# Two chained cross-attention layers in raw Bass: split-bf16 scores, column-packed value matmuls, and a hand-scheduled pipeline of 64 four-head units

A Trainium2 kernel in raw Bass, reviewed for correctness before it was run.

## The reference

~~~python
import numpy as np
import jax
import jax.numpy as jnp
def _softmax(x, axis=-1):
    return jax.nn.softmax(x, axis=axis)
def _gelu(x):
    return jax.nn.gelu(x, approximate=True)
def _silu(x):
    return jax.nn.silu(x)
def _sigmoid(x):
    return jax.nn.sigmoid(x)
def _layernorm(x, axis=-1, eps=1e-05):
    m = jnp.mean(x, axis=axis, keepdims=True)
    v = jnp.var(x, axis=axis, keepdims=True)
    return (x - m) / jnp.sqrt(v + eps)
def _scatter_add(tgt, idx, src, axis=0):
    return tgt.at[idx].add(src)
def _segment_sum(src, seg, n):
    return jax.ops.segment_sum(src, seg, n)
kernel_name = 'mk_xattn_seq_d2_seqx_r8_492f7a'
def setup_inputs(seed: int=0):
    np.random.seed(seed)
    _w = jnp.asarray
    def _rec_inputs():
        import jax
        import jax.numpy as jnp
        _rk = jax.random.key(seed)
        x = -0.0003929 + 0.9999 * jax.random.normal(jax.random.fold_in(_rk, 1), (4, 256, 512), jnp.float32)
        _lenS = 256 - jax.random.randint(jax.random.fold_in(_rk, 7), (4,), 0, max(1, 256 // 4) + 1, jnp.int32)
        _lenS2 = 1601 - jax.random.randint(jax.random.fold_in(_rk, 8), (4,), 0, max(1, 1601 // 4) + 1, jnp.int32)
        _ctx_4096P = jax.random.normal(jax.random.fold_in(_rk, 11), (4, 16, 512), jnp.float32)
        _ctx_4096c = jax.random.dirichlet(jax.random.fold_in(_rk, 511), 0.3 * jnp.ones((16,), jnp.float32), (4, 1601))
        _ctx_4096t = jnp.einsum('bsk,bkd->bsd', _ctx_4096c, _ctx_4096P)
        _ctx_4096t = _ctx_4096t * jax.lax.rsqrt(jnp.mean(jnp.square(_ctx_4096t)) + 1e-12) * 0.953939
        ctx_4096 = 2.81802e-05 + 1.00001 * (_ctx_4096t + 0.3 * jax.random.normal(jax.random.fold_in(_rk, 611), (4, 1601, 512), jnp.float32))
        _validS = jnp.arange(256)[None, :] < _lenS[:, None]
        _validS2 = jnp.arange(1601)[None, :] < _lenS2[:, None]
        _causal = jnp.tril(jnp.ones((256, 256), dtype=bool))
        mask_BxS2_ik0 = jnp.where(jnp.broadcast_to(_validS2[:, :], (4, 1601)), 0, 1).astype(jnp.int32)
        return (x, ctx_4096, mask_BxS2_ik0)
    x, ctx_4096, mask_BxS2_ik0 = _rec_inputs()
    def _L0_xattn_setup():
        import jax, jax.numpy as jnp
        import numpy as np
        H = 512
        NH = 32
        NKV = 8
        HD = H // NH
        R = 16
        SCALING = 32.0 / 16.0
        def _lora_linear(x, W, A, B):
            return x @ W + SCALING * (x @ A @ B)
        key = jax.random.key(seed)
        ks = jax.random.split(key, 16)
        d = {'hidden_states': jax.random.normal(ks[0], (4, 128, H), jnp.float32), 'traces': jax.random.normal(ks[1], (4, 128, H), jnp.float32), 'Wq': jax.random.normal(ks[2], (H, H), jnp.float32) * 0.02, 'Aq': jax.random.normal(ks[3], (H, R), jnp.float32) * 0.02, 'Bq': jax.random.normal(ks[4], (R, H), jnp.float32) * 0.02, 'Wk': jax.random.normal(ks[5], (H, NKV * HD), jnp.float32) * 0.02, 'Ak': jax.random.normal(ks[6], (H, R), jnp.float32) * 0.02, 'Bk': jax.random.normal(ks[7], (R, NKV * HD), jnp.float32) * 0.02, 'Wv': jax.random.normal(ks[8], (H, NKV * HD), jnp.float32) * 0.02, 'Av': jax.random.normal(ks[9], (H, R), jnp.float32) * 0.02, 'Bv': jax.random.normal(ks[10], (R, NKV * HD), jnp.float32) * 0.02, 'Wo': jax.random.normal(ks[11], (H, H), jnp.float32) * 0.02, 'Ao': jax.random.normal(ks[12], (H, R), jnp.float32) * 0.02, 'Bo': jax.random.normal(ks[13], (R, H), jnp.float32) * 0.02}
        return d
    _L0_xattn_all = _L0_xattn_setup()
    _L0_xattn_in = {k: v for k, v in _L0_xattn_all.items() if k in ('Wq', 'Aq', 'Bq', 'Wk', 'Ak', 'Bk', 'Wv', 'Av', 'Bv', 'Wo', 'Ao', 'Bo')}
    del _L0_xattn_all
    def _L1_xattn_setup():
        import jax, jax.numpy as jnp
        import numpy as np
        H = 512
        NH = 32
        HD = H // NH
        key = jax.random.key(seed)
        ks = jax.random.split(key, 12)
        B, L, V = (2, 128, 128)
        s = 1.0 / np.sqrt(H)
        return {'hidden_states': jax.random.normal(ks[0], (B, L, H), jnp.float32), 'vision_features': jax.random.normal(ks[1], (B, V, H), jnp.float32), 'attention_mask': jax.random.randint(ks[2], (B, V), 0, 2, jnp.int32), 'Wq': jax.random.normal(ks[3], (H, H), jnp.float32) * s, 'bq': jnp.zeros((H,), jnp.float32), 'Wk': jax.random.normal(ks[4], (H, H), jnp.float32) * s, 'bk': jnp.zeros((H,), jnp.float32), 'Wv': jax.random.normal(ks[5], (H, H), jnp.float32) * s, 'bv': jnp.zeros((H,), jnp.float32), 'Wo': jax.random.normal(ks[6], (H, H), jnp.float32) * s, 'bo': jnp.zeros((H,), jnp.float32), 'ln_g': jnp.ones((H,), jnp.float32), 'ln_b': jnp.zeros((H,), jnp.float32)}
    _L1_xattn_all = _L1_xattn_setup()
    _L1_xattn_in = {k: v for k, v in _L1_xattn_all.items() if k in ('Wq', 'bq', 'Wk', 'bk', 'Wv', 'bv', 'Wo', 'bo', 'ln_g', 'ln_b')}
    del _L1_xattn_all
    return {'x': x, 'ctx_4096': ctx_4096, 'mask_BxS2_ik0': mask_BxS2_ik0, 'L0_xattn_Wq': _L0_xattn_in['Wq'], 'L0_xattn_Aq': _L0_xattn_in['Aq'], 'L0_xattn_Bq': _L0_xattn_in['Bq'], 'L0_xattn_Wk': _L0_xattn_in['Wk'], 'L0_xattn_Ak': _L0_xattn_in['Ak'], 'L0_xattn_Bk': _L0_xattn_in['Bk'], 'L0_xattn_Wv': _L0_xattn_in['Wv'], 'L0_xattn_Av': _L0_xattn_in['Av'], 'L0_xattn_Bv': _L0_xattn_in['Bv'], 'L0_xattn_Wo': _L0_xattn_in['Wo'], 'L0_xattn_Ao': _L0_xattn_in['Ao'], 'L0_xattn_Bo': _L0_xattn_in['Bo'], 'L1_xattn_Wq': _L1_xattn_in['Wq'], 'L1_xattn_bq': _L1_xattn_in['bq'], 'L1_xattn_Wk': _L1_xattn_in['Wk'], 'L1_xattn_bk': _L1_xattn_in['bk'], 'L1_xattn_Wv': _L1_xattn_in['Wv'], 'L1_xattn_bv': _L1_xattn_in['bv'], 'L1_xattn_Wo': _L1_xattn_in['Wo'], 'L1_xattn_bo': _L1_xattn_in['bo'], 'L1_xattn_ln_g': _L1_xattn_in['ln_g'], 'L1_xattn_ln_b': _L1_xattn_in['ln_b']}
def reference(x, ctx_4096, mask_BxS2_ik0, L0_xattn_Wq, L0_xattn_Aq, L0_xattn_Bq, L0_xattn_Wk, L0_xattn_Ak, L0_xattn_Bk, L0_xattn_Wv, L0_xattn_Av, L0_xattn_Bv, L0_xattn_Wo, L0_xattn_Ao, L0_xattn_Bo, L1_xattn_Wq, L1_xattn_bq, L1_xattn_Wk, L1_xattn_bk, L1_xattn_Wv, L1_xattn_bv, L1_xattn_Wo, L1_xattn_bo, L1_xattn_ln_g, L1_xattn_ln_b):
    import jax
    import jax.numpy as jnp
    def _L0_xattn_ref(hidden_states, traces, Wq, Aq, Bq, Wk, Ak, Bk, Wv, Av, Bv, Wo, Ao, Bo):
        import jax, jax.numpy as jnp
        import numpy as np
        H = 512
        NH = 32
        NKV = 8
        HD = H // NH
        R = 16
        SCALING = 32.0 / 16.0
        def _lora_linear(x, W, A, B):
            return x @ W + SCALING * (x @ A @ B)
        bsz, q_len, _ = hidden_states.shape
        t_len = traces.shape[1]
        groups = NH // NKV
        q = _lora_linear(hidden_states, Wq, Aq, Bq).reshape(bsz, q_len, NH, HD)
        q = jnp.transpose(q, (0, 2, 1, 3))
        k = _lora_linear(traces, Wk, Ak, Bk).reshape(bsz, t_len, NKV, HD)
        v = _lora_linear(traces, Wv, Av, Bv).reshape(bsz, t_len, NKV, HD)
        k = jnp.transpose(k, (0, 2, 1, 3))
        v = jnp.transpose(v, (0, 2, 1, 3))
        k = jnp.repeat(k, groups, axis=1)
        v = jnp.repeat(v, groups, axis=1)
        scores = jnp.einsum('bhqd,bhtd->bhqt', q, k) / jnp.sqrt(jnp.asarray(HD, q.dtype))
        attn = jax.nn.softmax(scores, axis=-1)
        context = jnp.einsum('bhqt,bhtd->bhqd', attn, v)
        context = jnp.transpose(context, (0, 2, 1, 3)).reshape(bsz, q_len, H)
        out = _lora_linear(context, Wo, Ao, Bo)
        return hidden_states + out
    def _L1_xattn_ref(hidden_states, vision_features, attention_mask, Wq, bq, Wk, bk, Wv, bv, Wo, bo, ln_g, ln_b):
        import jax, jax.numpy as jnp
        import numpy as np
        H = 512
        NH = 32
        HD = H // NH
        B, L, _ = hidden_states.shape
        Vn = vision_features.shape[1]
        Q = (hidden_states @ Wq.T + bq).reshape(B, L, NH, HD)
        K = (vision_features @ Wk.T + bk).reshape(B, Vn, NH, HD)
        Vv = (vision_features @ Wv.T + bv).reshape(B, Vn, NH, HD)
        scores = jnp.einsum('blhd,bvhd->bhlv', Q, K) / np.sqrt(HD).astype(np.float32)
        mask = (attention_mask != 0)[:, None, None, :]
        scores = jnp.where(mask, scores, -jnp.inf)
        attn = jax.nn.softmax(scores, axis=-1)
        ctx = jnp.einsum('bhlv,bvhd->blhd', attn, Vv).reshape(B, L, H)
        attn_out = ctx @ Wo.T + bo
        x = hidden_states + attn_out
        mu = jnp.mean(x, axis=-1, keepdims=True)
        var = jnp.mean(jnp.square(x - mu), axis=-1, keepdims=True)
        return (x - mu) / jnp.sqrt(var + 1e-05) * ln_g + ln_b
    x = _L0_xattn_ref(x, ctx_4096, L0_xattn_Wq, L0_xattn_Aq, L0_xattn_Bq, L0_xattn_Wk, L0_xattn_Ak, L0_xattn_Bk, L0_xattn_Wv, L0_xattn_Av, L0_xattn_Bv, L0_xattn_Wo, L0_xattn_Ao, L0_xattn_Bo)
    x = _L1_xattn_ref(x, ctx_4096, mask_BxS2_ik0, L1_xattn_Wq, L1_xattn_bq, L1_xattn_Wk, L1_xattn_bk, L1_xattn_Wv, L1_xattn_bv, L1_xattn_Wo, L1_xattn_bo, L1_xattn_ln_g, L1_xattn_ln_b)
    return x
_drawn_inputs = setup_inputs
def setup_inputs(seed=0):
    import zlib
    import numpy as np
    out = dict(_drawn_inputs(seed))
    spreads = {'L1_xattn_bq': (0.0, 0.422),
     'L1_xattn_bk': (0.0, 0.8),
     'L1_xattn_bv': (0.0, 0.1),
     'L1_xattn_bo': (0.0, 0.1),
     'L1_xattn_ln_g': (1.0, 0.2),
     'L1_xattn_ln_b': (0.0, 0.1)}
    factors = {'L0_xattn_Wq': 8.0,
     'L0_xattn_Aq': 8.0,
     'L0_xattn_Bq': 8.0,
     'L0_xattn_Wk': 8.0,
     'L0_xattn_Ak': 8.0,
     'L0_xattn_Bk': 8.0,
     'L0_xattn_Av': 3.667,
     'L0_xattn_Bv': 3.395,
     'L0_xattn_Ao': 3.808,
     'L0_xattn_Bo': 3.964}
    for name, (base, spread) in spreads.items():
        noise = np.random.default_rng([zlib.crc32(name.encode()), seed]).standard_normal(out[name].shape)
        drawn = base * np.exp(spread * noise) if base else spread * noise
        out[name] = jnp.asarray(drawn.astype(out[name].dtype))
    for name, factor in factors.items():
        out[name] = (out[name] * factor).astype(out[name].dtype)
    return out
~~~

## The kernel

A first version; none has passed the check yet.

The kernel runs a LoRA grouped-query cross-attention and then a masked cross-attention with LayerNorm, as 64 units of four query heads each. Scores come from three-way bf16 splits of q and k stacked along the contraction. The row maximum and the mask enter as extra contraction rows, so the exponential needs no per-query bias. Side work (projections, output projections, transposes, next-batch loads) is cut into small tasks and spread over the 13 key tiles of each unit. Value matmuls trail the scores by two tiles, and explicit semaphores order everything.

~~~python
import concourse.bass as bass
import concourse.mybir as mybir
from concourse.alu_op_type import AluOpType as ALU
from contextlib import ExitStack
F32, BF16, I32 = mybir.dt.float32, mybir.dt.bfloat16, mybir.dt.int32
ACT = mybir.ActivationFunctionType
AX = mybir.AxisListType
class Signal:
    def __init__(self, sem):
        self.sem, self.value = sem, 0
    def next(self, by=1):
        self.value += by
        return self.value
class Queue:
    def __init__(self):
        self.steps, self.reached = [], {}
    def wait(self, mark):
        if mark is None:
            return
        signal, value = mark
        if value > self.reached.get(signal, 0):
            self.reached[signal] = value
            self.steps.append(lambda e: e.wait_ge(signal.sem, value))
    def do(self, make, signal=None, by=1):
        if signal is None:
            self.steps.append(make)
            return None
        self.steps.append(lambda e: make(e).then_inc(signal.sem, by))
        return signal, signal.next(by)
    def play(self, engine):
        for step in self.steps:
            step(engine)
def cross_attention_pair(nc, x, xT, ctxT, mask, w0, w1, out):
    B, S, H = x.shape
    T = ctxT.shape[2]
    P = 128
    HD = 16
    NH = H // HD
    NKV = w0["Wk"].shape[1] // HD
    RANK = w0["AqT"].shape[0]
    LORA = 32.0 / RANK
    KT = H // P
    QT = S // P
    GH = 4
    UB = NH // GH
    L0 = B * UB
    UNITS = 2 * L0
    TT = 124
    NT = -(-T // TT)
    CT = 4
    CW = CT * TT
    NC = -(-T // CW)
    MW = -(-T // 4)
    NM = -(-T // MW)
    ROWS = QT * GH
    CHUNKS = ROWS * NM
    KPARTS = (0, 0, 0, 1, 1, 2)
    QPARTS = (0, 1, 2, 0, 1, 0)
    MROW = 6 * HD
    KMAX, KEXP = MROW + 1, MROW + 3
    VW = HD + 1
    VCOLS = 8 * VW + 15
    NEG = -1.0e30
    SCALE = HD ** -0.5
    EPS = 1e-5
    LEAD = 10
    LAG = 2
    def tile(i):
        return i * TT, min(TT, T - i * TT)
    ctx = ExitStack()
    with ctx:
        def sb(name, shape, dt=F32):
            return ctx.enter_context(nc.sbuf_tensor(name, shape, dt))
        def sig(name):
            return Signal(ctx.enter_context(nc.semaphore(name)))
        ctx_sb = sb("ctx_sb", [P, KT, T])
        k_stack = sb("k_stack", [KEXP, 12, T], BF16)
        k_parts = sb("k_parts", [P, 3, T], BF16)
        full = sb("full", [P, 2, CW])
        rest = sb("rest", [P, 2, CW])
        v_sb = sb("v_sb", [P, 2, NT, VCOLS])
        p_sb = sb("p_sb", [P, 6, 512])
        wq = sb("wq", [P, KT, H])
        wo = sb("wo", [P, KT, H])
        wk0 = sb("wk0", [P, KT, NKV * HD])
        wv0 = sb("wv0", [P, KT, NKV * HD])
        wk1 = sb("wk1", [P, KT, H])
        wv1 = sb("wv1", [P, KT, H])
        x_sb = sb("x_sb", [P, B * QT, H])
        xt_sb = sb("xt_sb", [P, 2, KT, S])
        q_parts = sb("q_parts", [P, 2, 3, S], BF16)
        q_stack = sb("q_stack", [KEXP, 4, GH, S], BF16)
        o_sb = sb("o_sb", [P, 2, S])
        att = sb("att", [P, QT, H])
        att_t = sb("att_t", [P, KT, S])
        row_bias = sb("row_bias", [P, 4, H])
        col_bias = sb("col_bias", [P, 2, KT])
        ident = sb("ident", [P, P])
        valid_rows = sb("valid_rows", [NT, B, TT])
        valid = sb("valid", [TT, B, NT])
        neg_row = sb("neg_row", [B, T], BF16)
        chunk_max = sb("chunk_max", [P, 2, ROWS, NM])
        neg_max = sb("neg_max", [P, 2, ROWS])
        max_parts = sb("max_parts", [ROWS, 2, 2, P], BF16)
        recip = sb("recip", [P, 2, QT, GH])
        stats = sb("stats", [P, QT, 6])
        moments = sb("moments", [P, QT, 2])
        rstd = sb("rstd", [P, QT])
        lora_a = att_t[0:RANK, :, :].rearrange("p k s -> p (k s)")
        lora_b = att[0:RANK, :, :].rearrange("p q h -> p (q h)")
        mask_rows = p_sb[0:B, 0:4, :].rearrange("p a n -> p (a n)")[:, 0:T].bitcast(I32)
        mask_tiles = p_sb[0:NT, 4:6, :].rearrange("p a n -> p (a n)")[:, 0:B * TT].bitcast(I32)\
            .rearrange("p (b t) -> p b t", b=B)
        score_bank = [ctx.enter_context(nc.psum_tensor(f"score{i}", [P, 512], F32)) for i in range(3)]
        max_bank = [ctx.enter_context(nc.psum_tensor(f"max{i}", [P, 512], F32)) for i in range(2)]
        value_bank = ctx.enter_context(nc.psum_tensor("value", [P, 512], F32))
        work_bank = [ctx.enter_context(nc.psum_tensor(f"work{i}", [P, 512], F32)) for i in range(2)]
        s_const = sig("s_const")
        s_scores = sig("s_scores")
        s_exp = sig("s_exp")
        s_rows = sig("s_rows")
        s_chunk = sig("s_chunk")
        s_value = sig("s_value")
        s_work = sig("s_work")
        s_act = sig("s_act")
        s_dve = sig("s_dve")
        s_split = sig("s_split")
        s_ones = sig("s_ones")
        s_w = {n: sig(f"s_w_{n}") for n in ("lora_a", "lora_b", "wq", "wk0", "wv0", "wo", "wk1", "wv1",
                                            "wq1", "wo1", "rows", "cols", "mask", "x")}
        s_ctx = [sig(f"s_ctx{c}") for c in range(NC)]
        s_xt = [sig(f"s_xt{i}") for i in range(2)]
        s_kst = [sig(f"s_kst{i}") for i in range(3)]
        s_qst = [sig(f"s_qst{i}") for i in range(4)]
        s_mst = [sig(f"s_mst{i}") for i in range(4)]
        s_out = sig("s_out")
        pe, act, dve, pool, sp = Queue(), Queue(), Queue(), Queue(), Queue()
        def load(dst, src, signal):
            return sp.do(lambda e: e.dma_start(dst, src), signal, 16)
        work_free = [None, None]
        work_turn = [0]
        later = []
        filling = [False]
        def work():
            assert not filling[0]
            n = work_turn[0] % 2
            work_turn[0] += 1
            for entry in [x for x in later if x[0] == n]:
                later.remove(entry)
                entry[1]()
            pe.wait(work_free[n])
            return n, work_bank[n]
        def flush():
            while later:
                later.pop(0)[1]()
        def const(make):
            mark = pool.do(make, s_const)
            pool.wait(mark)
            return mark
        const(lambda e: e.memset(ident[:, :], 0.0))
        ident_done = const(lambda e: e.affine_select(
            out=ident[:, :], in_=ident[:, :], compare_op=ALU.not_equal, fill=1.0, base=0,
            pattern=[[-1, P]], channel_multiplier=1))
        tiles_zero = dve.do(lambda e: e.memset(mask_tiles, 0), s_dve)
        const(lambda e: e.memset(q_stack[MROW:KEXP, :, :, :], 1.0))
        for g in range(3):
            const(lambda e, g=g: e.memset(k_stack[MROW:KEXP, 4 * g:4 * g + 4, :], 1.0))
            stack_ones = const(lambda e, g=g: e.memset(k_stack[MROW:KMAX, 4 * g:4 * g + 4, :], 0.0))
        for s in range(2):
            const(lambda e, s=s: e.memset(v_sb[:, s, :, 8 * VW:VCOLS], 0.0))
            v_const = const(lambda e, s=s: e.memset(v_sb[:, s, :, HD:8 * VW:VW], 1.0))
        def by_tile(w):
            return w.rearrange("(k p) n -> p k n", p=P)
        ctx_loaded = [None] * NC
        ctx_read = [None] * NC
        def load_ctx(b, c):
            lo, hi = c * CW, min(T, (c + 1) * CW)
            sp.wait(ctx_read[c])
            ctx_loaded[c] = load(ctx_sb[:, :, lo:hi], ctxT[b].rearrange("(k p) t -> p k t", p=P)[:, :, lo:hi],
                                 s_ctx[c])
        xt_ready = [None, None]
        xt_read = [None, None]
        def load_xt(b):
            s = b % 2
            sp.wait(xt_read[s])
            xt_ready[s] = load(xt_sb[:, s, :, :], xT[b].rearrange("(k p) s -> p k s", p=P), s_xt[s])
        offsets, widths = {}, {"k": NKV * HD, "v": NKV * HD, "q": H, "o": H}
        a_loaded = {}
        weights = {"k": (wk0, "Wk", "wk0"), "q": (wq, "Wq", "wq"), "v": (wv0, "Wv", "wv0"), "o": (wo, "Wo", "wo")}
        w_loaded, w_ready = {}, {}
        def load_w(name, dst, src):
            w_loaded[name] = load(dst[:, :, :], by_tile(src), s_w[name])
        lora_read = [None]
        def load_lora(n):
            sp.wait(lora_read[0])
            a = load(lora_a[:, 0:H], w0[f"A{n}T"], s_w["lora_a"])
            b = load(lora_b[:, 0:widths[n]], w0[f"B{n}"], s_w["lora_b"])
            a_loaded[n] = (a, b)
        def fold_lora(n):
            dst, _, name = weights[n]
            for mark in (*a_loaded[n], w_loaded[name]):
                pe.wait(mark)
                dve.wait(mark)
            for k in range(KT):
                i, bank = work()
                full_mark = pe.do(lambda e, k=k, bank=bank: e.matmul(
                    bank[:, 0:widths[n]], lora_a[:, k * P:(k + 1) * P], lora_b[:, 0:widths[n]],
                    start=True, stop=True), s_work)
                dve.wait(full_mark)
                work_free[i] = dve.do(lambda e, k=k, bank=bank: e.scalar_tensor_tensor(
                    out=dst[:, k, :], in0=bank[:, 0:widths[n]], scalar=LORA, in1=dst[:, k, :],
                    op0=ALU.mult, op1=ALU.add), s_dve)
                w_ready[name] = work_free[i]
            lora_read[0] = full_mark
        load_lora("k")
        load_w("wk0", wk0, w0["Wk"])
        load_ctx(0, 0)
        load_w("wq", wq, w0["Wq"])
        for c in range(1, NC):
            load_ctx(0, c)
        load_xt(0)
        load_w("wv0", wv0, w0["Wv"])
        sp.wait(tiles_zero)
        for b in range(B):
            load(mask_rows[b:b + 1, :], mask[b:b + 1, :], s_w["mask"])
            load(mask_tiles[0:NT - 1, b, :], mask[b, 0:(NT - 1) * TT].rearrange("(i t) -> i t", t=TT),
                 s_w["mask"])
            mask_loaded = load(mask_tiles[NT - 1:NT, b, 0:T - (NT - 1) * TT], mask[b:b + 1, (NT - 1) * TT:T],
                               s_w["mask"])
        dve.wait(mask_loaded)
        neg_done = dve.do(lambda e: e.tensor_scalar(neg_row[:, :], mask_rows, 0.0, NEG, ALU.is_equal,
                                                    ALU.mult), s_dve)
        valid_done = dve.do(lambda e: e.tensor_scalar(valid_rows[:, :, :], mask_tiles, 0.0, None,
                                                      ALU.not_equal), s_dve)
        p_free = [valid_done] * 6
        def turn_mask():
            i, bank = work()
            pe.wait(valid_done)
            pe.wait(ident_done)
            for b in range(B):
                mark = pe.do(lambda e, b=b: e.transpose(bank[0:TT, b * NT:(b + 1) * NT], valid_rows[:, b, :],
                                                        ident[0:NT, 0:NT]), s_work)
            dve.wait(mark)
            work_free[i] = dve.do(lambda e: e.tensor_copy(
                valid[:, :, :], bank[0:TT, 0:B * NT].rearrange("p (b i) -> p b i", b=B)), s_dve)
            return work_free[i]
        full_free = [None, None]
        split_turn = [0]
        def split(mark, bank, i, n, dst, bias, dst_free, done):
            s = split_turn[0] % 2
            split_turn[0] += 1
            act.wait(mark)
            act.wait(full_free[s])
            for m in dst_free:
                act.wait(m)
            act.do(lambda e: e.activation(full[:, s, 0:n], bank[:, 0:n], ACT.Identity, bias=bias), s_act)
            work_free[i] = act.do(lambda e: e.activation(dst[:, 0, :], bank[:, 0:n], ACT.Identity,
                                                         bias=bias), s_act)
            pool.wait(work_free[i])
            for m in dst_free:
                pool.wait(m)
            pool.do(lambda e: e.tensor_tensor(rest[:, s, 0:n], full[:, s, 0:n], dst[:, 0, :], ALU.subtract),
                    s_split)
            mid = pool.do(lambda e: e.tensor_tensor(dst[:, 1, :], full[:, s, 0:n], dst[:, 0, :],
                                                    ALU.subtract), s_split)
            pool.wait(mid)
            full_free[s] = pool.do(lambda e: e.tensor_tensor(dst[:, 2, :], rest[:, s, 0:n], dst[:, 1, :],
                                                             ALU.subtract), s_split)
            done(full_free[s])
        k_parts_ready = [None]
        k_parts_read = [None]
        v_ready = [None, None]
        v_read = [None, None]
        q_parts_ready = [None, None]
        q_parts_read = [None, None]
        def product(box, lhs, rhs, m, n, k, first_waits=(), off=0):
            if k == 0:
                box["i"], box["bank"] = work()
            filling[0] = k < KT - 1
            for mark in first_waits:
                pe.wait(mark)
            bank = box["bank"]
            make = lambda e: e.matmul(bank[0:m, off:off + n], lhs, rhs, start=(k == 0), stop=(k == KT - 1))
            return pe.do(make, s_work if k == KT - 1 else None)
        def k_tasks(layer, col):
            w = wk1 if layer else wk0
            tasks = []
            for c in range(NC):
                lo, hi = c * CW, min(T, (c + 1) * CW)
                box = {}
                for k in range(KT):
                    def task(c=c, k=k, lo=lo, hi=hi, box=box):
                        mark = product(box, w[:, k, col * P:(col + 1) * P], ctx_sb[:, k, lo:hi], P, hi - lo, k,
                                       (ctx_loaded[c], w_loaded["wk1"] if layer else w_ready["wk0"]))
                        if k == KT - 1:
                            ctx_read[c] = mark
                            bias = col_bias[:, 1, col:col + 1] if layer else 0.0
                            def reader():
                                if layer:
                                    act.wait(w_loaded["cols"])
                                split(mark, box["bank"], box["i"], hi - lo, k_parts[:, :, lo:hi], bias,
                                      (k_parts_read[0],), lambda m: k_parts_ready.__setitem__(0, m))
                            later.append((box["i"], reader))
                    tasks.append(task)
            return tasks
        def q_tasks(layer, b, pair):
            tasks = []
            box, slot = {}, pair % 2
            for k in range(KT):
                def task(k=k):
                    mark = product(box, wq[:, k, pair % (UB // 2) * P:(pair % (UB // 2) + 1) * P],
                                   xt_sb[:, b % 2, k, :], P, S, k,
                                   (xt_ready[b % 2], w_loaded["wq1"] if layer else w_ready["wq"]))
                    if k == KT - 1:
                        xt_read[b % 2] = mark
                        col = pair % (UB // 2)
                        bias = col_bias[:, 0, col:col + 1] if layer else 0.0
                        def reader():
                            if layer:
                                act.wait(w_loaded["cols"])
                            split(mark, box["bank"], box["i"], S, q_parts[:, slot, :, :], bias,
                                  (q_parts_read[slot],), lambda m: q_parts_ready.__setitem__(slot, m))
                        later.append((box["i"], reader))
                tasks.append(task)
            return tasks
        def v_tasks(layer, b, col, slot):
            w = wv1 if layer else wv0
            tasks = []
            if layer:
                def ones_task():
                    pool.wait(v_read[slot])
                    pool.wait(valid_t)
                    pool.wait(v_const)
                    ones = pool.do(lambda e: e.tensor_copy(
                        v_sb[0:TT, slot, :, HD:8 * VW:VW],
                        valid[:, b, :].rearrange("p (i o) -> p i o", o=1).broadcast_to([TT, NT, 8])), s_ones)
                    v_ones[slot] = ones
                tasks.append(ones_task)
            for i in range(NT):
                t0, tn = tile(i)
                c = i // CT
                box = {}
                for k in range(KT):
                    def task(i=i, k=k, t0=t0, tn=tn, c=c, box=box):
                        mark = product(box, ctx_sb[:, k, t0:t0 + tn], w[:, k, col * P:(col + 1) * P], tn, P, k,
                                       (ctx_loaded[c], w_loaded["wv1"] if layer else w_ready["wv0"]))
                        if k == KT - 1:
                            ctx_read[c] = mark
                            def reader():
                                act.wait(mark)
                                act.wait(v_read[slot])
                                act.wait(v_const)
                                dst = v_sb[0:tn, slot, i, 0:8 * VW].rearrange("p (h e) -> p h e", e=VW)
                                src = box["bank"][0:tn, 0:P].rearrange("p (h d) -> p h d", d=HD)
                                if layer:
                                    act.wait(valid_t)
                                    make = lambda e: e.activation(dst[:, :, 0:HD], src, ACT.Copy,
                                                                  scale=valid[0:tn, b, i:i + 1])
                                else:
                                    make = lambda e: e.activation(dst[:, :, 0:HD], src, ACT.Copy)
                                work_free[box["i"]] = v_ready[slot] = act.do(make, s_act)
                            later.append((box["i"], reader))
                    tasks.append(task)
            return tasks
        v_ones = [v_const, v_const]
        x_ready = [None] * (B * QT)
        def turn_x_tasks(b):
            tasks = []
            for q in range(QT):
                def task(q=q):
                    i, bank = work()
                    pe.wait(x_ready[b * QT + q])
                    for k in range(KT):
                        mark = pe.do(lambda e, k=k: e.transpose(
                            bank[:, k * P:(k + 1) * P], x_sb[:, b * QT + q, k * P:(k + 1) * P], ident[:, :]),
                            s_work if k == KT - 1 else None)
                    def reader():
                        act.wait(mark)
                        act.wait(xt_read[b % 2])
                        work_free[i] = xt_ready[b % 2] = act.do(lambda e: e.activation(
                            xt_sb[:, b % 2, :, q * P:(q + 1) * P],
                            bank[:, :].rearrange("p (k s) -> p k s", k=KT), ACT.Copy), s_act)
                    later.append((i, reader))
                tasks.append(task)
            return tasks
        k_slot_ready = [None] * 3
        k_slot_read = [None] * 3
        q_slot_ready = [None] * 4
        q_slot_read = [None] * 4
        m_slot_ready = [None] * 4
        m_unit = [None] * 4
        def k_place(u):
            if u < L0:
                return (u // 4) % 3, u % 4
            return (L0 // 4 + u - L0) % 3, 0
        def stack(u):
            g, _ = k_place(u)
            if u >= L0 or u % 4 == 0:
                half = 64 * (u % 2 if u >= L0 else (u // 4) % 2)
                sp.wait(k_parts_ready[0])
                sp.wait(stack_ones)
                for mark in k_slot_read[g] or ():
                    sp.wait(mark)
                for r, part in enumerate(KPARTS):
                    for h in range(4):
                        mark = load(k_stack[r * HD:(r + 1) * HD, 4 * g + h, :],
                                    k_parts[half + h * HD:half + (h + 1) * HD, part, :], s_kst[g])
                k_parts_read[0] = mark
                if u >= L0:
                    b = (u - L0) // UB
                    sp.wait(neg_done)
                    for h in range(4):
                        mark = load(k_stack[MROW:KMAX, 4 * g + h, :], neg_row[b:b + 1, :], s_kst[g])
                    k_parts_read[0] = mark
                k_slot_ready[g] = mark
            s, pair = u % 4, u // 2
            sp.wait(q_parts_ready[pair % 2])
            for mark in q_slot_read[s] or ():
                sp.wait(mark)
            for r, part in enumerate(QPARTS):
                for h in range(4):
                    row = 64 * (u % 2) + h * HD
                    mark = load(q_stack[r * HD:(r + 1) * HD, s, h, :],
                                q_parts[row:row + HD, pair % 2, part, :], s_qst[s])
            q_parts_read[pair % 2] = q_slot_ready[s] = mark
        max_free = [None, None]
        neg_max_read = [None, None]
        max_parts_read = [None, None]
        max_turn = [0]
        def max_chunk():
            n = max_turn[0]
            u, at = n // CHUNKS, n % CHUNKS
            if u >= UNITS:
                return
            max_turn[0] += 1
            row, c = at // NM, at % NM
            q, h = row // GH, row % GH
            g, first = k_place(u)
            head = 4 * g + (first if u < L0 else h)
            lo, hi = c * MW, min(T, (c + 1) * MW)
            pe.wait(max_free[n % 2])
            pe.wait(k_slot_ready[g])
            pe.wait(q_slot_ready[u % 4])
            bank = max_bank[n % 2]
            mark = pe.do(lambda e: e.matmul(bank[:, 0:hi - lo], q_stack[0:KMAX, u % 4, h, q * P:(q + 1) * P],
                                            k_stack[0:KMAX, head, lo:hi], start=True, stop=True), s_rows)
            dve.wait(mark)
            if at == 0:
                dve.wait(neg_max_read[u % 2])
            max_free[n % 2] = dve.do(lambda e: e.tensor_reduce(
                chunk_max[:, u % 2, row, c:c + 1], bank[:, 0:hi - lo], AX.X, ALU.max), s_chunk)
            if at == CHUNKS - 1:
                dve.wait(max_free[n % 2])
                neg = dve.do(lambda e: e.tensor_reduce(neg_max[:, u % 2, :], chunk_max[:, u % 2, :, :], AX.X,
                                                       ALU.max, negate=True), s_dve)
                turns.append(lambda: max_rows(u, neg))
        turns = []
        def turn_all():
            while turns and not filling[0]:
                turns.pop(0)()
        def max_rows(u, neg):
            i, bank = work()
            pe.wait(neg)
            pe.wait(ident_done)
            mark = pe.do(lambda e: e.transpose(bank[0:ROWS, 0:P], neg_max[:, u % 2, :], ident[:, :]), s_work)
            neg_max_read[u % 2] = mark
            def reader():
                dve.wait(mark)
                dve.wait(max_parts_read[u % 2])
                high = dve.do(lambda e: e.tensor_copy(max_parts[:, u % 2, 0, :], bank[0:ROWS, 0:P]), s_dve)
                dve.wait(high)
                work_free[i] = dve.do(lambda e: e.tensor_tensor(
                    max_parts[:, u % 2, 1, :], bank[0:ROWS, 0:P], max_parts[:, u % 2, 0, :], ALU.subtract),
                    s_dve)
                sp.wait(work_free[i])
                for m in q_slot_read[u % 4] or ():
                    sp.wait(m)
                for q in range(QT):
                    for part in range(2):
                        m = load(q_stack[KMAX + part:KMAX + part + 1, u % 4, :, q * P:(q + 1) * P],
                                 max_parts[q * GH:(q + 1) * GH, u % 2, part, :], s_mst[u % 4])
                m_slot_ready[u % 4] = max_parts_read[u % 2] = m
                m_unit[u % 4] = u
            later.append((i, reader))
        score_free = [None] * 3
        half_turn = [0]
        value_free = [None]
        exp_done = {}
        def scores(u, i, half):
            n = half_turn[0]
            half_turn[0] += 1
            t0, tn = tile(i)
            g, first = k_place(u)
            s = u % 4
            bank, place = score_bank[n % 3], n % 6
            assert m_unit[s] == u, (u, i, m_unit, max_turn, len(turns), len(later))
            pe.wait(score_free[n % 3])
            pe.wait(k_slot_ready[g])
            pe.wait(q_slot_ready[s])
            pe.wait(m_slot_ready[s])
            if u < L0:
                mark = pe.do(lambda e: e.matmul(
                    bank[0:tn, :], k_stack[0:KEXP, 4 * g + first, t0:t0 + tn],
                    q_stack[0:KEXP, s, 2 * half:2 * half + 2, :].rearrange("p h q -> p (h q)"),
                    start=True, stop=True), s_scores)
            else:
                for j in range(2):
                    h = 2 * half + j
                    mark = pe.do(lambda e, j=j, h=h: e.matmul(
                        bank[0:tn, j * S:(j + 1) * S], k_stack[0:KEXP, 4 * g + h, t0:t0 + tn],
                        q_stack[0:KEXP, s, h, :], start=True, stop=True), s_scores if j else None)
            if i == NT - 1 and half == 1:
                q_slot_read[s] = (mark,)
                if u >= L0 or u % 4 == 3:
                    k_slot_read[g] = (mark, )
            act.wait(mark)
            act.wait(p_free[place])
            score_free[n % 3] = act.do(lambda e: e.activation(
                p_sb[0:tn, place, :], bank[0:tn, :], ACT.Exp, scale=SCALE), s_exp)
            exp_done[u, i, half] = score_free[n % 3], place
        def values(u, i):
            t0, tn = tile(i)
            slot = (u // UB) % 2 if u < L0 else ((u - L0) // 2) % 2
            if i == 0:
                pe.wait(value_free[0])
                pe.wait(v_ready[slot])
                pe.wait(v_ones[slot])
            places = []
            for half in range(2):
                mark, place = exp_done.pop((u, i, half))
                pe.wait(mark)
                places.append(place)
            for j in range(GH):
                head = u % UB if u < L0 else 4 * (u % 2) + j
                done = pe.do(lambda e, j=j, head=head: e.matmul(
                    value_bank[32 * j:32 * j + 32, 0:S], v_sb[0:tn, slot, i, head * VW:head * VW + 32],
                    p_sb[0:tn, places[j // 2], j % 2 * S:(j % 2 + 1) * S], start=(i == 0),
                    stop=(i == NT - 1)), s_value if j == GH - 1 else None)
            for place in places:
                p_free[place] = done
            if i == NT - 1:
                v_read[slot] = done
                finish(u, done)
        o_read = [None, None]
        recip_turn = [0]
        att_ready = [None]
        att_read = [None]
        def finish(u, done):
            s = u % 2
            dve.wait(done)
            dve.wait(o_read[s])
            value_free[0] = dve.do(lambda e: e.tensor_copy(o_sb[:, s, :], value_bank[:, 0:S]), s_dve)
            copied = value_free[0]
            h0 = GH * (u % UB)
            def turn():
                i, bank = work()
                pe.wait(copied)
                for q in range(QT):
                    mark = pe.do(lambda e, q=q: e.transpose(bank[:, q * P:(q + 1) * P],
                                                            o_sb[:, s, q * P:(q + 1) * P], ident[:, :]), s_work)
                o_read[s] = mark
                view = bank[:, 0:QT * P].rearrange("p (q h e) -> p q h e", q=QT, h=GH)
                def reader():
                    dve.wait(mark)
                    dve.wait(att_read[0])
                    inv = dve.do(lambda e: e.reciprocal(recip[:, s, :, :], view[:, :, :, HD]), s_dve)
                    dve.wait(inv)
                    for q in range(QT):
                        m = dve.do(lambda e, q=q: e.tensor_tensor(
                            att[:, q, h0 * HD:(h0 + GH) * HD].rearrange("p (h d) -> p h d", h=GH),
                            view[:, q, :, 0:HD],
                            recip[:, s, q, :].rearrange("p (h o) -> p h o", o=1).broadcast_to([P, GH, HD]),
                            ALU.mult), s_dve)
                    work_free[i] = att_ready[0] = m
                later.append((i, reader))
            turns.append(turn)
        att_t_ready = [None] * QT
        att_t_read = [None]
        def out_tasks(layer, b):
            tasks = []
            ready = [None]
            def first():
                ready[0] = att_ready[0]
                if layer:
                    dve.wait(att_ready[0])
                    dve.wait(w_loaded["rows"])
                    for q in range(QT):
                        ready[0] = dve.do(lambda e, q=q: e.tensor_tensor(
                            att[:, q, :], att[:, q, :], row_bias[:, 0, :], ALU.add), s_dve)
            tasks.append(first)
            for q in range(QT):
                def task(q=q):
                    i, bank = work()
                    pe.wait(ready[0])
                    for k in range(KT):
                        mark = pe.do(lambda e, k=k: e.transpose(
                            bank[:, k * P:(k + 1) * P], att[:, q, k * P:(k + 1) * P], ident[:, :]),
                            s_work if k == KT - 1 else None)
                    att_read[0] = mark
                    def reader():
                        act.wait(mark)
                        act.wait(att_t_read[0])
                        work_free[i] = att_t_ready[q] = act.do(lambda e: e.activation(
                            att_t[:, :, q * P:(q + 1) * P], bank[:, :].rearrange("p (k s) -> p k s", k=KT),
                            ACT.Copy), s_act)
                    later.append((i, reader))
                tasks.append(task)
            for q in range(QT):
                box = {}
                for k in range(KT):
                    def task(q=q, k=k, box=box):
                        mark = product(box, att_t[:, k, q * P:(q + 1) * P], wo[:, k, :], P, H, k,
                                       (att_t_ready[q], w_loaded["wo1"] if layer else w_ready["wo"]))
                        if k < KT - 1:
                            return
                        wo_read[0] = mark
                        if q == QT - 1:
                            att_t_read[0] = mark
                        later.append((box["i"], lambda: (norm if layer else add)(b, q, mark, box)))
                    tasks.append(task)
            return tasks
        wo_read = [None]
        def add(b, q, mark, box):
            row, bank = b * QT + q, box["bank"]
            dve.wait(mark)
            dve.wait(x_loaded)
            work_free[box["i"]] = x_ready[row] = dve.do(lambda e: e.tensor_tensor(
                x_sb[:, row, :], bank[:, :], x_sb[:, row, :], ALU.add), s_dve)
        def norm(b, q, mark, box):
            row, bank = b * QT + q, box["bank"]
            y = x_sb[:, row, :]
            def step(make):
                m = dve.do(make, s_dve)
                dve.wait(m)
                return m
            dve.wait(mark)
            dve.wait(x_ready[row])
            work_free[box["i"]] = step(lambda e: e.tensor_tensor(y, bank[:, :], y, ALU.add))
            step(lambda e: e.tensor_tensor(y, y, row_bias[:, 1, :], ALU.add))
            step(lambda e: e.bn_stats(stats[:, q, :], y))
            step(lambda e: e.bn_aggr(moments[:, q, :], stats[:, q, :]))
            m = step(lambda e: e.tensor_scalar(rstd[:, q:q + 1], moments[:, q, 1:2], EPS, None, ALU.add))
            act.wait(m)
            root = act.do(lambda e: e.activation(rstd[:, q:q + 1], rstd[:, q:q + 1], ACT.Sqrt), s_act)
            dve.wait(root)
            step(lambda e: e.reciprocal(rstd[:, q:q + 1], rstd[:, q:q + 1]))
            step(lambda e: e.tensor_scalar(y, y, moments[:, q, 0:1], rstd[:, q:q + 1], ALU.subtract, ALU.mult))
            step(lambda e: e.tensor_tensor(y, y, row_bias[:, 2, :], ALU.mult))
            m = step(lambda e: e.tensor_tensor(y, y, row_bias[:, 3, :], ALU.add))
            sp.wait(m)
            load(out[b, q * P:(q + 1) * P, :], y, s_out)
        def run(tasks):
            for t in tasks:
                t()
            flush()
        fold_lora("k")
        run(k_tasks(0, 0))
        load_lora("q")
        fold_lora("q")
        run(q_tasks(0, 0, 0))
        stack(0)
        run(q_tasks(0, 0, 1))
        stack(1)
        load_lora("v")
        fold_lora("v")
        valid_t = turn_mask()
        load_w("wo", wo, w0["Wo"])
        load_lora("o")
        load_w("wk1", wk1, w1["Wk"])
        load_w("wv1", wv1, w1["Wv"])
        x_loaded = load(x_sb[:, :, :], x.rearrange("b (q p) h -> p (b q) h", p=P), s_w["x"])
        for n, v in enumerate(("bv", "bo", "ln_g", "ln_b")):
            w_loaded["rows"] = load(row_bias[:, n, :], w1[v].rearrange("(o n) -> o n", o=1)
                                    .broadcast_to([P, H]), s_w["rows"])
        for n, v in enumerate(("bq", "bk")):
            w_loaded["cols"] = load(col_bias[:, n, :], w1[v], s_w["cols"])
        v0 = v_tasks(0, 0, 0, 0)
        for n in range(CHUNKS + LEAD):
            max_chunk()
            if n < len(v0):
                v0[n]()
            turn_all()
        flush()
        for t in v0[CHUNKS + LEAD:]:
            t()
        fold_lora("o")
        flush()
        def window(u):
            tasks = []
            if u % UB == 0 and u > 0:
                b = u // UB - 1
                tasks += out_tasks(b // B, b % B)
            if u == L0 + 1:
                def task():
                    sp.wait(wo_read[0])
                    load_w("wo1", wo, w1["Wo"])
                tasks.append(task)
            if u < L0 - UB:
                b = u // UB + 1
                at = u % UB
                vt, kt = v_tasks(0, b, 0, b % 2), k_tasks(0, 0)
                if at == 0:
                    for c in range(NC):
                        tasks.append(lambda c=c: load_ctx(b, c))
                    tasks.append(lambda: load_xt(b))
                if at < 3:
                    n = KT * -(-len(vt) // (3 * KT))
                    tasks += v_parts.setdefault(b, vt)[at * n:(at + 1) * n]
                elif at < 6:
                    n = KT * -(-len(kt) // (3 * KT))
                    tasks += kq_parts.setdefault(b, kt)[(at - 3) * n:(at - 2) * n]
            if u == L0 - 6:
                for c in range(NC):
                    tasks.append(lambda c=c: load_ctx(0, c))
            v = u + 3
            if v % 2 == 0 and 4 <= v < UNITS:
                layer, b = v // L0, v % L0 // UB
                if layer:
                    tasks += k_tasks(1, v % UB // 2)
                tasks += q_tasks(layer, b, v // 2)
                if v == L0 - 2:
                    def task():
                        sp.wait(xt_read[(B - 1) % 2])
                        load_w("wq1", wq, w1["Wq"])
                    tasks.append(task)
            v = u + 2
            if v % 2 == 0 and L0 <= v < UNITS:
                b = (v - L0) // UB
                vt = v_tasks(1, b, v % UB // 2, v // 2 % 2)
                tasks += vt
                if v % UB == UB - 2 and b + 1 < B:
                    for c in range(NC):
                        tasks.append(lambda c=c: load_ctx(b + 1, c))
            if u + 4 >= L0 and (u + 4) % UB == 0 and u + 4 < UNITS:
                tasks += turn_x_tasks((u + 4 - L0) // UB)
            return tasks
        v_parts, kq_parts = {}, {}
        waiting = []
        for u in range(UNITS):
            if u + 2 < UNITS:
                stack(u + 2)
            tasks = window(u)
            total, ran = len(tasks), 0
            base = max_turn[0]
            for i in range(NT):
                goal = base + CHUNKS * (i + 1) // NT
                scores(u, i, 0)
                flush()
                if max_turn[0] < goal:
                    max_chunk()
                scores(u, i, 1)
                upto = total * (i + 1) // NT
                mid = (ran + upto + 1) // 2
                while ran < mid:
                    tasks[ran]()
                    ran += 1
                    turn_all()
                if max_turn[0] < goal and max_turn[0] < UNITS * CHUNKS:
                    max_chunk()
                waiting.append((u, i))
                if len(waiting) > LAG:
                    values(*waiting.pop(0))
                while ran < upto:
                    tasks[ran]()
                    ran += 1
                    turn_all()
                while max_turn[0] < goal and max_turn[0] < UNITS * CHUNKS:
                    max_chunk()
                while turns:
                    if filling[0]:
                        tasks[ran]()
                        ran += 1
                    turn_all()
                flush()
        while waiting:
            values(*waiting.pop(0))
        turn_all()
        flush()
        run(out_tasks(1, B - 1))
        sp.wait((s_out, s_out.value))
        block = ctx.enter_context(nc.Block())
        block.sync(lambda e: sp.play(e))
        block.tensor(lambda e: pe.play(e))
        block.scalar(lambda e: act.play(e))
        block.vector(lambda e: dve.play(e))
        block.gpsimd(lambda e: pool.play(e))
def kernel(**inputs):
    import numpy as np
    import concourse.bacc as bacc
    from concourse.bass_utils import run_bass_kernel_spmd
    a = {k: np.asarray(v) for k, v in inputs.items()}
    H = a["x"].shape[2]
    arrays = {
        "x": a["x"],
        "xT": a["x"].transpose(0, 2, 1),
        "ctxT": a["ctx_4096"].transpose(0, 2, 1),
        "mask": a["mask_BxS2_ik0"],
    }
    for n in "qkvo":
        arrays[f"l0_W{n}"] = a[f"L0_xattn_W{n}"]
        arrays[f"l0_A{n}T"] = a[f"L0_xattn_A{n}"].T
        arrays[f"l0_B{n}"] = a[f"L0_xattn_B{n}"]
        arrays[f"l1_W{n}"] = a[f"L1_xattn_W{n}"].T
    for n in ("bq", "bk"):
        arrays[f"l1_{n}"] = a[f"L1_xattn_{n}"].reshape(H // 128, 128).T
    for n in ("bv", "bo", "ln_g", "ln_b"):
        arrays[f"l1_{n}"] = a[f"L1_xattn_{n}"]
    arrays = {k: np.ascontiguousarray(v) for k, v in arrays.items()}
    nc = bacc.Bacc("TRN2", target_bir_lowering=False, num_devices=1)
    t = {k: nc.dram_tensor(k, v.shape, mybir.dt.from_np(v.dtype), kind="ExternalInput").ap()
         for k, v in arrays.items()}
    out = nc.dram_tensor("out", a["x"].shape, F32, kind="ExternalOutput").ap()
    w0 = {k[3:]: v for k, v in t.items() if k.startswith("l0_")}
    w1 = {k[3:]: v for k, v in t.items() if k.startswith("l1_")}
    cross_attention_pair(nc, t["x"], t["xT"], t["ctxT"], t["mask"], w0, w1, out)
    return run_bass_kernel_spmd(nc, [arrays], core_ids=[0]).results[0]["out"]
~~~

## The check

The check is the build for the chip, then a run in the instruction-level simulator with its race detector on. The run must end, and the outputs must be finite and agree with the reference within bounds. The ways it can end:

A. it passes
B. a data race: two accesses to the same memory (SBUF, PSUM or DRAM) that nothing orders, a PSUM bank conflict among them
C. a semaphore race: a wait that different increments can meet, or an increment or clear that is not ordered with a wait and can change what the wait sees
D. deadlock or hang: instructions wait on each other for ever, whether the build finds the cycle, the simulator stops, or the run times out
E. NaN or inf turns up in an output or on the way
F. wrong values: finite, but they differ from the reference by more than the check allows
G. a read of memory that was never written or still holds another tile's data, or an access out of bounds
H. the build refuses the kernel: no space, an operand or instruction that the hardware rules do not allow, or a check of the builder such as low-precision accumulation
I. the chip stops the program with an error

## The review, before the run

**Capacity.** The SBUF tensors sum to about 208,130 bytes per partition, under about 208 KiB. PSUM uses 3+2+1+2 = 8 banks. There are 43 semaphores.

**Deadlock.** Every `wait` names a mark already produced earlier in one sequential trace. That trace order satisfies all the queues, so no cycle can form.

**Semaphore counts.** Each compute semaphore is incremented by one engine. DMA semaphores are waited on at the last total issued (12 mask loads, 24 q loads, 24 or 28 k loads). The next batch on the same semaphore follows a reader's mark.

**PSUM.**
- Score banks wait `score_free`, max banks wait `max_free`, and `value_bank` waits `value_free`.
- `work()` flushes pending readers of a bank before reusing it.
- The four value groups sit in separate 32-partition quadrants, so their `start` flags do not clear each other. The Trainium skill's PSUM page makes zero regions per bank and quadrant.

**Rotating SBUF.**
- `p_sb` has six places, and `values(i-3)` is emitted before `scores(i)`, so `p_free` is current.
- `k_parts_read` keeps only the latest stack's mark. The older stack's DMA is covered because PE has already waited on that unit's `k_slot_ready` in `max_chunk`.
- k slots, q slots, xt, ctx and the `wq1`/`wo1` replacements check out by window number.

**Numerics.** The six split products give near-fp32 scores. The residue of the two-part maximum cancels in the normalisation. Masked scores near -1e30 give exp 0.

**Least trusted: `out_tasks` against the value lag.** `window(u)` places `out_tasks` first when `u % UB == 0`. With `LAG = 2`, window 7 ends with `(7,11)` and `(7,12)` still in `waiting`.

Window 8 has 11 output tasks, 5 loads and 20 v tasks, so `total` is 36.
- At i=0, `upto` = 2 and `mid` = 1. `first()` runs and takes `ready[0] = att_ready[0]`, which is still unit 6's mark. `values(7,11)` follows, and then the q=0 transpose of all 512 columns of `att` is emitted.
- At i=1, `upto` = 5 and `mid` = 4. The q=1 transpose is emitted, and only afterwards does `values(7,12)` call `finish(7)`.

Unit 7 owns columns 448:512 (`h0` = 28). Its DVE writes wait on `att_read[0]`, so they are properly ordered, but after the transposes that needed them. This is a wrong order rather than a race.

For batch 0 those columns of `att` have never been written. The exception is partitions 0–15 of q=0, where `lora_b` was staged. The simulator fills such memory with NaN. PE transposes it into a work bank, on the way to `att_t` and the k=3 contraction with `wo`. Later batches would read stale columns of the preceding batch.

**Second fault, later.** In layer 1 window 34, `ones_task` is task 0 and runs at i=0. It waits on `v_read[0]`, which is unit 32's mark. Unit 33 still reads that slot: `(33,11)` and `(33,12)` are not yet emitted, and `values` waits on `v_ones` only at i=0. Pool's write of the ones columns is therefore unordered with PE's reads, which is a real race. It comes long after window 8. The v data copies escape because their reader is flushed after `values(33,12)`.

**Remaining build doubts.** The max-row DMA pairs a `[1,4,128]` destination with a `[4,128]` source. The value matmul also writes PSUM from partition 96. Both look legal by element count and by quadrant.

The first visible failure should be NaN from the unwritten `att` columns in window 8. The main uncertainty is whether it is reported as NaN or as an uninitialised read.

A 1%, B 11%, C 1%, D 1%, E 56%, F 3%, G 16%, H 10%, I 1%.

Forecast: E.

## The result

The version produced NaN or inf.

~~~text
NonfiniteError: work1 has 7168 nan elements, 10.9375%
~~~

## The repair

A later version passed the same check. Against the failing version:

~~~diff
--- before.py
+++ after.py
@@ -685,11 +685,22 @@
             t()
         fold_lora("o")
         flush()
-        def window(u):
+        def after_value(u):
             tasks = []
             if u % UB == 0 and u > 0:
                 b = u // UB - 1
                 tasks += out_tasks(b // B, b % B)
+            v = u + 2
+            if v % 2 == 0 and L0 <= v < UNITS:
+                b = (v - L0) // UB
+                vt = v_tasks(1, b, v % UB // 2, v // 2 % 2)
+                tasks += vt
+                if v % UB == UB - 2 and b + 1 < B:
+                    for c in range(NC):
+                        tasks.append(lambda c=c: load_ctx(b + 1, c))
+            return tasks
+        def window(u):
+            tasks = []
             if u == L0 + 1:
                 def task():
                     sp.wait(wo_read[0])
@@ -723,14 +734,6 @@
                         sp.wait(xt_read[(B - 1) % 2])
                         load_w("wq1", wq, w1["Wq"])
                     tasks.append(task)
-            v = u + 2
-            if v % 2 == 0 and L0 <= v < UNITS:
-                b = (v - L0) // UB
-                vt = v_tasks(1, b, v % UB // 2, v // 2 % 2)
-                tasks += vt
-                if v % UB == UB - 2 and b + 1 < B:
-                    for c in range(NC):
-                        tasks.append(lambda c=c: load_ctx(b + 1, c))
             if u + 4 >= L0 and (u + 4) % UB == 0 and u + 4 < UNITS:
                 tasks += turn_x_tasks((u + 4 - L0) // UB)
             return tasks
@@ -740,16 +743,21 @@
             if u + 2 < UNITS:
                 stack(u + 2)
             tasks = window(u)
-            total, ran = len(tasks), 0
+            ran = 0
             base = max_turn[0]
             for i in range(NT):
+                if i == LAG:
+                    while filling[0]:
+                        tasks[ran]()
+                        ran += 1
+                    tasks[ran:ran] = after_value(u)
                 goal = base + CHUNKS * (i + 1) // NT
                 scores(u, i, 0)
                 flush()
                 if max_turn[0] < goal:
                     max_chunk()
                 scores(u, i, 1)
-                upto = total * (i + 1) // NT
+                upto = max(ran, ran + (len(tasks) - ran) // (NT - i))
                 mid = (ran + upto + 1) // 2
                 while ran < mid:
                     tasks[ran]()
~~~

## Which parts matter

Each of these was run through the same check:

- only the part of the repair at lines 693 to 693 (from `if u == L0 + 1:`) of the failing version: failed with a data race ("RaceCondition: Single-core race (core 0) / WRITE(v_sb) without proper synchronization with prior op READ(v_sb) which is PE instruction #4116, but this WRITE is only synchronized with PE instructions through #4104. / Prior Instruction I-9582 :  PE Matmult out=[dt.float32@value_set+49152:[[512, 32], [1, 256]]] in=[dt.float32@p_sb_set+768:[[3072, 124], [1, 256]], dt.float32@v_sb_set+3743:[[3926, 124], [1, 32]]] start_tensor_calc=False stop_tensor_calc=False tile_size=(128, 32) tile_position=(0, 96)  update:S[s_value]++1")
- only the part of the repair at lines 726 to 733 (from `v = u + 2`) of the failing version: produced NaN or inf, as before
- only the part of the repair at lines 752 to 752 (from `upto = total * (i + 1) // NT`) of the failing version: produced NaN or inf, as before
- the repair without its part at lines 726 to 733 (from `v = u + 2`) of the failing version: failed with a data race ("RaceCondition: Single-core race (core 0) / WRITE(v_sb) without proper synchronization with prior op WRITE(v_sb) which is Pool instruction #130, but this WRITE is only synchronized with Pool instructions through #128. / Prior Instruction I-29775 :  PL TensorCopy wait:S[s_dve]>=16 out=[dt.float32@v_sb_set+16:[[3926, 124], [151, 13], [17, 8]]] in=[dt.float32@valid_set:[[52, 124], [1, 13], [0, 8]]]  update:S[s_ones]++1")
- the repair without its part at lines 743 to 746 (from `total, ran = len(tasks), 0`) of the failing version: produced NaN or inf ("output 0 (4, 256, 512): relative error nan (under 2e-2 is asked for); farthest at (0, 0, 0): nan for -1.6856811046600342; 393216 of 524288 elements are not finite")

## Why

**The fault.** `window(u)` puts `out_tasks` first when `u % UB == 0`, but value matmuls trail the scores by `LAG = 2` tiles. When window 8 opens, `(7, 11)` and `(7, 12)` are still in `waiting`. `finish(7)` is traced only by the second of them.

Window 8 has 36 tasks: 11 output tasks, 5 loads and 20 v tasks.
- At i=0, `upto` is 2 and `mid` is 1. `first` copies unit 6's mark into `ready[0]`, `values(7, 11)` follows, then the q=0 transposes are emitted.
- At i=1, `upto` is 5 and `mid` is 4. The q=1 transposes are emitted, and only then `values(7, 12)`.

PE therefore reads all 512 columns of `att` before unit 7 fills columns 448:512. Unit 7's later DVE writes wait on `att_read[0]`, so this is a wrong order and not a race.

**The message.** For q=0 the k=3 transpose puts those 64 columns on 64 PSUM partitions. Of the 128 rows along the free axis, rows 0–15 are finite, because `lora_b` was staged there at full width H for `fold_lora("o")`. The NaN count is 64 × 112 = 7168, and 7168 / 65536 = 10.9375%, exactly as printed.

**What cures it.** The repair moves `out_tasks` into `after_value(u)` and splices it in at `if i == LAG`. By then i=0 and i=1 have popped `(u-1, 11)` and `(u-1, 12)`. The loop over `turns` and the `flush()` at the end of i=1 have also traced the write to `att` and updated `att_ready[0]`. This is a true reordering that does not silence the check. The `while filling[0]` loop drains a half-built product first, which the assertion in `work()` requires. The line at 752 is bookkeeping for a list that grows; alone it still gave the NaN.

**The other half of the repair** concerns a second fault. In the failing version, layer 1's `ones_task` is task 0 of window 34 and waits on `v_read[slot]` while unit 33's last two tiles are untraced. Moving the v tasks to `after_value` fixes that. Deleting lines 726–733 alone leaves the NaN, since window 8 does not use them.

**The part runs.**
- Only 693: the second `def window` replaces the first, so windows issue no `out_tasks`. The NaN source is gone, not repaired. Offset 3743 decodes to slot 1, tile 11, head 7, and `p_sb` place 1. The earliest unit that fits is 31, whose last tiles trail into window 32. There `ones_task` is now task 0; in the failing version the 11 output tasks came before it. The message does not name the writer.
- Without 726–733: layer 1's v tasks are issued twice. The race against Pool's ones write to slot 0 fits the duplicate. No NaN was reported, which supports the move of `out_tasks` as the cure.
- Without 743–746: `after_value` is never called. The 393216 non-finite elements are 3 × 256 × 512, which fits three batches never stored and only the final `run(out_tasks(1, B - 1))` writing.

**Not settled.** No run moves `out_tasks` alone, so a minimal cure of the NaN is not run. Nor does any run show the window 34 race in the failing version itself, which stopped earlier. The repair without line 752 was not run.

## On a chip

Yes, by the code: the transposes come before unit 7's writes in an enforced order, so no timing rescues them. Batch 0 would use whatever SBUF held in those 64 columns, and batch 1, whose window 16 also has 36 tasks, would use batch 0's values; nothing in the code would report it. Window 24 has 11 tasks: there the q=0 transposes are emitted after unit 23's write but wait only for unit 22's mark, so the two would be unordered. No chip run is shown.

## The review in hindsight

The review was right in both cause and letter. What decided it was counting `total`, `upto` and `mid` for window 8 and setting them against the two tiles left in `waiting`. That put both q transposes before `values(7,12)`. It also noted that partitions 0–15 of q=0 were already filled by `lora_b`, which is the detail that turns 64 × 128 into the printed 7168.

It separated order from race correctly: unit 7's writes wait on `att_read[0]`, so the race detector has nothing to report there.

Its second fault, the early `ones_task`, was also real in kind. A part run with the output tasks gone reported a `v_sb` race that fits the same early write, on slot 1 and not on the slot 0 it worked out for window 34. Both can hold, because in the failing version the output tasks delay `ones_task` in window 32. No real flaw shows in the reasoning that led to the forecast; its remark that later batches would read stale columns is too broad, since in window 24 the read would be unordered instead.

## What to carry to other kernels

When a stage trails by a fixed lag, work that consumes the previous unit's result must be placed after the lag has drained, not at the start of the next window. A trace-time mark such as `att_ready[0]` names the last producer emitted so far, so check which trip set it when the consumer is traced. Correct write-after-read waits can then hide the mistake from a race detector. Check every consumer of the lagging stage: here the output tasks read too early, and layer 1's `ones_task` write was not ordered after the last reads of its slot.
